# A change to a kernel

A Trainium2 kernel in raw Bass. Each change is traced through the code before it is run; then its result is given, and at the end why.

## The inputs

From the reference program:

~~~python
kernel_name = 'mk_cond_seq_d1_seqx_r8_391b67'
~~~

The reference program's inputs, by name, type and shape:

~~~text
x: float32 [128, 32, 128]
cond_1024: float32 [128, 128]
L0_cond_W_ada: float32 [128, 768]
L0_cond_b_ada: float32 [768]
L0_cond_Wq: float32 [128, 128]
L0_cond_bq: float32 [128]
L0_cond_Wk: float32 [128, 128]
L0_cond_bk: float32 [128]
L0_cond_Wv: float32 [128, 128]
L0_cond_bv: float32 [128]
L0_cond_Wo: float32 [128, 128]
L0_cond_bo: float32 [128]
L0_cond_W1: float32 [128, 512]
L0_cond_b1: float32 [512]
L0_cond_W2: float32 [512, 128]
L0_cond_b2: float32 [128]
~~~

## The kernel

This version passes the check below. Parts that the changes do not touch are left out, as marked.

~~~python
from contextlib import ExitStack
import concourse.bass as bass
from concourse import mybir
F32 = mybir.dt.float32
ALU = mybir.AluOpType
ACT = mybir.ActivationFunctionType
AX = mybir.AxisListType
class Step:
    def __init__(self, pair, parity):
        self.pair, self.parity = pair, parity
        self.t = pair * 2 + parity
    def plus(self, d):
        parity = (self.parity + d) % 2
        return Step(self.pair + (self.parity + d - parity) // 2, parity)
def dit_block(nc, x, cond, W_ada, b_ada, Wq, bq, Wk, bk, Wv, bv, Wo, bo, W1, b1, W2, b2, out):
    B, N, D = x.shape
    P = 128
    HD = 8
    H = D // HD
    Q4 = 4
    HQ = H // Q4
    FF = W1.shape[1]
    FC = FF // P
    GROUPS = B // Q4
    SB = 4
    T = SB * P
    NS = GROUPS // SB
    BS = SB * Q4
# ... lines 29 to 35 stand in the diff
        def sb(name, shape):
            return ctx.enter_context(nc.sbuf_tensor(name, shape, F32))
        def pb(name):
            return ctx.enter_context(nc.psum_tensor(name, [P, T], F32))
        def sem(name):
            return ctx.enter_context(nc.semaphore(name))
        x_sb = sb("x_sb", [P, NS * T])
        wada_sb = sb("wada_sb", [P, 6 * D])
        cond_sb = sb("cond_sb", [B, D])
        condT = sb("condT", [D, B])
# ... lines 46 to 54 stand in the diff
        bn = sb("bn", [P, GROUPS, 6])
        mean = [sb(f"mean{i}", [P, GROUPS]) for i in (1, 2)]
        rstd = [sb(f"rstd{i}", [P, GROUPS]) for i in (1, 2)]
        ln_dif, ln_m2, ln_sq, ln_var = (sb(n, [P, GROUPS]) for n in ("ln_dif", "ln_m2", "ln_sq", "ln_var"))
# ... lines 59 to 65 stand in the diff
        vexp = [sb(f"vexp{i}", [P, BS, Q4, HQ, VW]) for i in range(2)]
        smax = [sb(f"smax{i}", [P, H]) for i in range(2)]
        sdif = [sb(f"sdif{i}", [P, H * N]) for i in range(2)]
        prob = [sb(f"prob{i}", [P, H * N]) for i in range(2)]
        probT = [sb(f"probT{i}", [P, H * N]) for i in range(2)]
        rsum = [sb(f"rsum{i}", [P, H]) for i in range(2)]
        attn = [sb(f"attn{i}", [P, SB, D]) for i in range(2)]
        attnT = sb("attnT", [P, T])
        zT = sb("zT", [D, T])
        hid = sb("hid", [P, FC, T])
        ps_s = [pb("ps_s0"), pb("ps_s1")]
# ... lines 77 to 89 stand in the diff
        (q_ps, k_ps, v_ps, q_ready, k_ready, v_ready, vx_ready, vexp_ready) = map(sem, (
            "q_ps", "k_ps", "v_ps", "q_ready", "k_ready", "v_ready", "vx_ready", "vexp_ready"))
        kexp_in = [sem(f"kexp_in{i}") for i in range(2)]
        (s_ps, max_ready, dif_ready, prob_ready, probT_ps, probT_ready, o_ps, rsum_ready, attn_ready) = map(sem, (
            "s_ps", "max_ready", "dif_ready", "prob_ready", "probT_ps", "probT_ready", "o_ps", "rsum_ready",
            "attn_ready"))
        (attnT_ps, attnT_ready, wo_ps, z_ready, zT_ps, x2_ready) = map(sem, (
            "attnT_ps", "attnT_ready", "wo_ps", "z_ready", "zT_ps", "x2_ready"))
        (ff_ps, hid_ready, w2_ps, z2_ready, z2T_ps, y_ready, y_out) = map(sem, (
            "ff_ps", "hid_ready", "w2_ps", "z2_ready", "z2T_ps", "y_ready", "y_out"))
        def tokens(t):
            return x_sb[:, bass.ds(t * T, T)]
        def ada(r, t):
            return adaT[:, r, bass.ds(t * BS, BS)].unsqueeze(2).to_broadcast([D, BS, N])
        def per_batch(ap):
            return ap.rearrange("p (b q) -> p b q", q=N)
        def per_group(stat, t):
            return stat[:, bass.ds(t * SB, SB)].unsqueeze(2).to_broadcast([P, SB, D])
        SHIFT1, SCALE1, GATE1, SHIFT2, SCALE2, GATE2 = range(6)
        block = ctx.enter_context(nc.Block())
        def both_phases_loop(eng, body):
            body(Step(0, 0), True, False)
            with eng.Fori(0, (NS - 2) // 2) as i:
                body(Step(i, 1), False, False)
                body(Step(i + 1, 0), False, False)
# ... lines 115 to 142 stand in the diff
            with sp.Fori(0, NS) as t:
                sp.wait_ge(y_ready, t + 1 + FREE)
                sp.dma_start(out[bass.ds(t * BS, BS)].rearrange("(g b) q d -> (b q) g d", g=SB),
                             tokens(t).rearrange("p (g d) -> p g d", g=SB)).then_inc(y_out, 16)
# ... lines 147 to 169 stand in the diff
                nc.gpsimd.tensor_tensor(xn3, x3, per_group(mean[ln], s.t), ALU.subtract).then_inc(xn_sub, 1)
                pool.wait_ge(xn_sub, s.t + 1 + n)
                pool.wait_ge(consts_ready, 1)
                nc.gpsimd.tensor_tensor(xn3, xn3, per_group(rstd[ln], s.t), ALU.mult).then_inc(xn_ready, 1)
            def shift(s, ln):
                n = ln * NS
                pool.wait_ge(h_scaled, s.t + 1 + n)
                pool.wait_ge(consts_ready, 1)
                h = per_batch(hT[s.parity][:, :])
                nc.gpsimd.tensor_tensor(h, h, ada(SHIFT2 if ln else SHIFT1, s.t), ALU.add).then_inc(h_ready, 1)
# ... lines 180 to 192 stand in the diff
            for p in range(2):
# ... lines 194 to 231 stand in the diff
        def _(pe):
            for done in (attnT_ps, wo_ps, zT_ps, w2_ps, z2T_ps):
# ... lines 234 to 240 stand in the diff
                last.then_inc(xnT_ps, 1)
            def project(s, w, bank, done):
                nc.tensor.matmul(bank[:, :], w[:, :], hT[s.parity][:, :], start=True, stop=True).then_inc(done, 1)
            def scores(s, j):
                for b in range(Q4):
                    q = slice(j * P + b * N, j * P + (b + 1) * N)
                    last = nc.tensor.matmul(ps_s[j % 2][b * N:(b + 1) * N, :], qT[s.parity][:, q],
                                            kexp[s.parity][:, :, q], start=True, stop=True)
                last.then_inc(s_ps, 1)
            def prob_transposes(j):
                for g in range(HQ):
                    c = slice(g * P, (g + 1) * P)
                    last = nc.tensor.transpose(ps_p[j % 2][:, c], prob[j % 2][:, c], ident[:, :])
                last.then_inc(probT_ps, 1)
            def values(s, j):
                for b in range(Q4):
                    for g in range(HQ):
                        o = g * Q4 * VW
                        last = nc.tensor.matmul(ps_o[j % 2][b * N:(b + 1) * N, o:o + Q4 * VW],
                                                probT[j % 2][:, g * P + b * N:g * P + (b + 1) * N],
# ... lines 261 to 276 stand in the diff
            project(Step(0, 0), wq_sb, ps_m[0], q_ps)
# ... lines 278 to 298 stand in the diff
                        else:
                            pe.wait_ge(x2_ready, s.t - 1 + FREE)
                        xn_transposes(s.plus(1), 0)
                    if j == 1 and not final:
                        pe.wait_ge(h_scaled, s.t + 2)
                        project(s.plus(1), wq_sb, ps_m[0], q_ps)
                    if j == 2 and not final:
                        pe.wait_ge(q_ready, s.t + 2)
# ... lines 307 to 323 stand in the diff
                            pe.wait_ge(k_ready, 1)
# ... lines 325 to 331 stand in the diff
            def attn_transposes(s, k_read):
                pe.wait_ge(attn_ready, s.t * SB + SB)
                pe.wait_ge(k_ready, k_read)
                for j in range(SB):
                    last = nc.tensor.transpose(ps_m[1][:, j * P:(j + 1) * P], attn[s.parity][:, j, :], ident[:, :])
                last.then_inc(attnT_ps, 1)
            def out_project(s):
                pe.wait_ge(attnT_ready, s.t + 1)
                nc.tensor.matmul(ps_m[1][:, :], wo_sb[:, :], attnT[:, :], start=True, stop=True).then_inc(wo_ps, 1)
            def branch_transposes(s, v_read):
                pe.wait_ge(v_ready, v_read)
                pe.wait_ge(z_ready, s.t + 1 + FREE)
# ... lines 344 to 390 stand in the diff
        def _(act):
            act.dma_start(wada_sb[:, :], W_ada).then_inc(w_ada_in, 16)
            act.dma_start(cond_sb[:, :], cond).then_inc(w_ada_in, 16)
            for dst, src in ((wk_sb, Wk), (wq_sb, Wq), (wv_in, Wv)):
                act.dma_start(dst[:, :], src).then_inc(w_qkv_in, 16)
            act.dma_start(wo_sb[:, :], Wo).then_inc(w_late_in, 16)
# ... lines 397 to 417 stand in the diff
                if not early:
                    act.wait_ge(o_ps, s.t * SB - SB)
                rows = slice(h4 * N, (h4 + 1) * N)
                nc.scalar.activation(vexp[s.parity][rows, :, h4, :, 0:HD],
                                     vx[rows, :].rearrange("k (b g d) -> k b g d", b=BS, g=HQ),
# ... lines 423 to 428 stand in the diff
            def take_probT(n, j, early=False):
                act.wait_ge(probT_ps, n + 1)
# ... lines 431 to 449 stand in the diff
                    if j == 1 and not final:
# ... lines 451 to 478 stand in the diff
            steps = [0]
            def ln_link(instruction):
                steps[0] += 1
                instruction.then_inc(ln_step, 1)
                dve.wait_ge(ln_step, steps[0])
            def group_stats(t, j):
                nc.vector.bn_stats(bn[:, bass.ds(t * SB + j, 1), :],
                                   x_sb[:, bass.ds(t * T + j * D, D)]).then_inc(bn_done, 1)
            def combine(ln, c0, c1):
                c = slice(c0, c1)
                me, m2e, mo, m2o = (bn[:, c, i] for i in (1, 2, 4, 5))
                nc.vector.tensor_tensor(mean[ln][:, c], me, mo, ALU.add).then_inc(ln_step, 1)
                nc.vector.tensor_tensor(ln_dif[:, c], me, mo, ALU.subtract).then_inc(ln_step, 1)
                steps[0] += 2
                ln_link(nc.vector.tensor_tensor(ln_m2[:, c], m2e, m2o, ALU.add))
                nc.vector.tensor_scalar(mean[ln][:, c], mean[ln][:, c], 0.5, None, ALU.mult).then_inc(ln_step, 1)
                nc.vector.scalar_tensor_tensor(ln_sq[:, c], ln_dif[:, c], 0.25, ln_dif[:, c], ALU.mult,
                                               ALU.mult).then_inc(ln_step, 1)
                steps[0] += 2
                ln_link(nc.vector.tensor_scalar(ln_m2[:, c], ln_m2[:, c], 1.0 / D, EPS, ALU.mult, ALU.add))
                nc.vector.tensor_tensor(ln_var[:, c], ln_m2[:, c], ln_sq[:, c], ALU.add).then_inc(ln_ready, 1)
# ... lines 500 to 515 stand in the diff
                dve.wait_ge(s_ps, n + 1)
                if not early:
                    dve.wait_ge(dif_ready, n - 1)
                nc.vector.tensor_reduce(smax[j % 2][:, :], heads, axis=AX.X, op=ALU.max).then_inc(max_ready, 1)
                dve.wait_ge(max_ready, n + 1)
                if not early:
                    dve.wait_ge(prob_ready, n - 1)
                nc.vector.tensor_tensor(sdif[j % 2][:, :].rearrange("p (h k) -> p h k", h=H), heads,
                                        smax[j % 2][:, :].unsqueeze(2).to_broadcast([P, H, N]),
                                        ALU.subtract).then_inc(dif_ready, 1)
            def normalize_heads(s, j, n, early):
                heads = ps_o[j % 2][:, 0:H * VW].rearrange("p (h w) -> p h w", w=VW)
                dve.wait_ge(o_ps, n + 1)
                if not early:
                    dve.wait_ge(attn_ready, n - 1)
                nc.vector.reciprocal(rsum[j % 2][:, :].unsqueeze(2), heads[:, :, HD:VW]).then_inc(rsum_ready, 1)
                dve.wait_ge(rsum_ready, n + 1)
                if j == 0 and not early:
                    dve.wait_ge(attnT_ps, s.t - 1 + FREE)
                nc.vector.tensor_tensor(attn[s.parity][:, j, :].rearrange("p (h d) -> p h d", d=HD),
                                        heads[:, :, 0:HD], rsum[j % 2][:, :].unsqueeze(2).to_broadcast([P, H, HD]),
                                        ALU.mult).then_inc(attn_ready, 1)
            def gate(s, r, bias, bank, ps_done, zT_read, done):
                dve.wait_ge(ps_done, s.t + 1 + FREE)
                dve.wait_ge(zT_read, s.t + FREE)
                nc.vector.scalar_tensor_tensor(per_batch(zT[:, :]), per_batch(bank[:, :]), biasT[:, bias:bias + 1],
                                               ada(r, s.t), ALU.add, ALU.mult).then_inc(done, 1)
# ... lines 543 to 621 stand in the diff
_INS = ['x', 'cond_1024', 'L0_cond_W_ada', 'L0_cond_b_ada', 'L0_cond_Wq', 'L0_cond_bq', 'L0_cond_Wk', 'L0_cond_bk',
        'L0_cond_Wv', 'L0_cond_bv', 'L0_cond_Wo', 'L0_cond_bo', 'L0_cond_W1', 'L0_cond_b1', 'L0_cond_W2',
        'L0_cond_b2']
def kernel(**inputs):
    import numpy as _np
# ... lines 627 to 640 left out
~~~

## The check

Each version is built for the chip and then run in the instruction-level simulator with its race detector on. The run must end, and the outputs must be finite and agree with the reference within bounds. A version can fail by a data race, a semaphore race, a deadlock, NaN or inf, wrong values, a read of memory that it has not written, or a refusal by the build. The simulator fills memory that was never written with NaN and refuses most reads of bytes that still belong to an earlier tile.

## Change 1, to the kernel above

~~~diff
--- before.py
+++ after.py
@@ -29,7 +29,7 @@
     VW = HD + 1
     EPS = 1e-05
     SCALE = float(1.0 / (HD ** 0.5))
-    KINC = 16 * H
+    KINC = 16 * HQ
     FREE = 1
     assert N == 32 and D == P and B % (Q4 * SB) == 0 and NS % 2 == 0
     with ExitStack() as ctx:
@@ -46,9 +46,12 @@
         wq_sb, wk_sb, wv_in, wv_sb, wo_sb = (sb(n, [P, D]) for n in ("wq_sb", "wk_sb", "wv_in", "wv_sb", "wo_sb"))
         w1_sb = sb("w1_sb", [P, FF])
         w2_sb = sb("w2_sb", [P, FC * D])
-        bias_rows = sb("bias_rows", [P, P])
-        biasT = sb("biasT", [P, 15])
-        ADA_B, Q_B, K_B, O_B, F2_B, F1_B, V_B = 0, 6, 7, 8, 9, 10, 14
+        bias_rows = [sb(f"bias_rows{i}", [P, P]) for i in range(2)]
+        NB0, NB1 = 9, 2 + FC
+        biasT = sb("biasT", [P, NB0 + NB1])
+        ADA_B, Q_B, K_B, V_B, O_B, F2_B, F1_B = 0, 6, 7, 8, NB0, NB0 + 1, NB0 + 2
+        kmask = sb("kmask", [P, Q4])
+        kbias = sb("kbias", [P, Q4])
         adaT = sb("adaT", [D, 6, B])
         ident = sb("ident", [P, P])
         minus_half = sb("minus_half", [P, GROUPS])
@@ -59,7 +62,7 @@
         xn = [sb(f"xn{i}", [P, T]) for i in range(2)]
         hT = [sb(f"hT{i}", [D, T]) for i in range(2)]
         qT = [sb(f"qT{i}", [P, T]) for i in range(2)]
-        kT = [sb(f"kT{i}", [P, T]) for i in range(2)]
+        kTm = sb("kTm", [P, Q4, T])
         vT = sb("vT", [P, T])
         vx = sb("vx", [P, T])
         kexp = [sb(f"kexp{i}", [P, H, T]) for i in range(2)]
@@ -77,13 +80,14 @@
         ps_p = [pb("ps_p0"), pb("ps_p1")]
         ps_o = [pb("ps_o0"), pb("ps_o1")]
         ps_m = [pb("ps_m0"), pb("ps_m1")]
-        ps_ff = [ps_s[0], ps_s[1], ps_m[1], ps_o[1]]
+        ps_ff = [ps_s[0], ps_s[1], ps_o[1], ps_p[1]]
         x_in = [sem(f"x_in{t}") for t in range(NS)]
-        (w_ada_in, w_qkv_in, w_late_in, rows_in) = map(sem, ("w_ada_in", "w_qkv_in", "w_late_in", "rows_in"))
+        (w_ada_in, w_qkv_in, w_late_in) = map(sem, ("w_ada_in", "w_qkv_in", "w_late_in"))
+        rows_in = [sem(f"rows_in{i}") for i in range(2)]
         (rows_zero, id_zero, id_ready, consts_ready, kexp_zero, vexp_zero, vexp_ones, wv_ready) = map(sem, (
             "rows_zero", "id_zero", "id_ready", "consts_ready", "kexp_zero", "vexp_zero", "vexp_ones", "wv_ready"))
-        (setupT_ready, setupT_copied, ada_ps, ada_ready) = map(sem, (
-            "setupT_ready", "setupT_copied", "ada_ps", "ada_ready"))
+        (setupT_ready, setupT_copied, ada_ps, ada_ready, kmask_ready, kbias_ready, table_loaded) = map(sem, (
+            "setupT_ready", "setupT_copied", "ada_ps", "ada_ready", "kmask_ready", "kbias_ready", "table_loaded"))
         (bn_done, ln_step, ln_ready, rstd_ready, xn_sub, xn_ready) = map(sem, (
             "bn_done", "ln_step", "ln_ready", "rstd_ready", "xn_sub", "xn_ready"))
         (xnT_ps, h_scaled, h_ready) = map(sem, ("xnT_ps", "h_scaled", "h_ready"))
@@ -115,28 +119,36 @@
             body(Step(NS // 2 - 1, 1), False, True)
         @block.sync
         def _(sp):
-            for t in range(NS):
+            def load_x(t):
                 sp.dma_start(x_sb[:, t * T:(t + 1) * T].rearrange("p (g d) -> p g d", g=SB),
                              x[t * BS:(t + 1) * BS].rearrange("(g b) q d -> (b q) g d", g=SB)).then_inc(x_in[t], 16)
-                if t == 0:
-                    sp.wait_ge(rows_zero, 1)
-                    rows = [(b_ada, ADA_B, 6), (bq, Q_B, 1), (bk, K_B, 1), (bo, O_B, 1), (b2, F2_B, 1), (b1, F1_B, FC)]
-                    for src, r, n in rows:
-                        sp.dma_start(bias_rows[r:r + n, :], src.rearrange("(r p) -> r p", p=P)).then_inc(rows_in, 16)
-                    sp.dma_start(bias_rows[V_B:V_B + 1, :].rearrange("o (h g d) -> o h g d", h=Q4, g=HQ),
-                                 bv.rearrange("(o g h d) -> o h g d", o=1, g=HQ, h=Q4)).then_inc(rows_in, 16)
-            def expand_k(s):
+            def load_row(i, src, r, n):
+                sp.dma_start(bias_rows[i][r:r + n, :], src.rearrange("(r p) -> r p", p=P)).then_inc(rows_in[i], 16)
+            load_x(0)
+            sp.wait_ge(rows_zero, 2)
+            load_row(0, b_ada, ADA_B, 6)
+            load_row(0, bk, K_B, 1)
+            load_row(0, bq, Q_B, 1)
+            sp.dma_start(bias_rows[0][V_B:V_B + 1, :].rearrange("o (h g d) -> o h g d", h=Q4, g=HQ),
+                         bv.rearrange("(o g h d) -> o h g d", o=1, g=HQ, h=Q4)).then_inc(rows_in[0], 16)
+            load_x(1)
+            load_x(2)
+            load_row(1, bo, 0, 1)
+            load_row(1, b2, 1, 1)
+            load_row(1, b1, 2, FC)
+            for t in range(3, NS):
+                load_x(t)
+            def expand_k(s, early=False):
                 sp.wait_ge(k_ready, s.t + 1)
-                sp.wait_ge(s_ps, s.t * SB - SB)
-                for h in range(H):
-                    rows = slice(h * HD, (h + 1) * HD)
-                    sp.dma_start(kexp[s.parity][rows, h, :], kT[s.parity][rows, :]).then_inc(kexp_in[s.parity], 16)
+                if not early:
+                    sp.wait_ge(s_ps, s.t * SB - SB)
+                for g in range(HQ):
+                    rows = slice(g * Q4 * HD, (g + 1) * Q4 * HD)
+                    sp.dma_start(kexp[s.parity][rows, g * Q4:(g + 1) * Q4, :],
+                                 kTm[rows, :, :]).then_inc(kexp_in[s.parity], 16)
             for t in range(2):
-                sp.wait_ge(kexp_zero, t + 2)
-                sp.wait_ge(k_ready, t + 1)
-                for h in range(H):
-                    rows = slice(h * HD, (h + 1) * HD)
-                    sp.dma_start(kexp[t][rows, h, :], kT[t][rows, :]).then_inc(kexp_in[t], 16)
+                sp.wait_ge(kexp_zero, 2 * t + 2)
+                expand_k(Step(0, t), True)
             with sp.Fori(1, NS // 2) as i:
                 expand_k(Step(i, 0))
                 expand_k(Step(i, 1))
@@ -147,23 +159,21 @@
             sp.wait_ge(y_out, 16 * NS)
         @block.gpsimd
         def _(pool):
-            pool.memset(bias_rows[:, :], 0.0).then_inc(rows_zero, 1)
+            for i in range(2):
+                pool.memset(bias_rows[i][:, :], 0.0).then_inc(rows_zero, 1)
             pool.memset(ident[:, :], 0.0).then_inc(id_zero, 1)
             pool.memset(minus_half[:, :], -0.5).then_inc(consts_ready, 1)
             pool.wait_ge(id_zero, 1)
             pool.affine_select(out=ident[:, :], in_=ident[:, :], compare_op=ALU.not_equal, fill=1.0, base=0,
                                pattern=[[-1, P]], channel_multiplier=1).then_inc(id_ready, 1)
-            pool.wait_ge(w_qkv_in, 48)
-            pool.tensor_copy(wv_sb[:, :].rearrange("p (h g d) -> p h g d", h=Q4, g=HQ),
-                             wv_in[:, :].rearrange("p (g h d) -> p h g d", h=Q4, g=HQ)).then_inc(wv_ready, 1)
-            pool.memset(kexp[0][:, H // 2:H, :], 0.0).then_inc(kexp_zero, 1)
             def rstd_of(ln, c0, c1, count):
                 pool.wait_ge(ln_ready, count)
                 pool.tensor_tensor(rstd[ln][:, c0:c1], ln_var[:, c0:c1], minus_half[:, c0:c1],
                                    ALU.pow).then_inc(rstd_ready, 1)
-            def normalize(s, ln):
+            def normalize(s, ln, unused=False):
                 n = ln * NS
-                pool.wait_ge(xnT_ps, s.t - 1 + n)
+                if not unused:
+                    pool.wait_ge(xnT_ps, s.t - 1 + n)
                 pool.wait_ge(consts_ready, 1)
                 x3 = tokens(s.t).rearrange("p (g d) -> p g d", g=SB)
                 xn3 = xn[s.parity][:, :].rearrange("p (g d) -> p g d", g=SB)
@@ -180,13 +190,15 @@
             pool.wait_ge(consts_ready, 1)
             rstd_of(0, 0, SB, 1)
             pool.wait_ge(rstd_ready, 1)
-            x3 = tokens(0).rearrange("p (g d) -> p g d", g=SB)
-            xn3 = xn[0][:, :].rearrange("p (g d) -> p g d", g=SB)
-            nc.gpsimd.tensor_tensor(xn3, x3, per_group(mean[0], 0), ALU.subtract).then_inc(xn_sub, 1)
-            pool.wait_ge(xn_sub, 1)
-            nc.gpsimd.tensor_tensor(xn3, xn3, per_group(rstd[0], 0), ALU.mult).then_inc(xn_ready, 1)
+            normalize(Step(0, 0), 0, True)
+            pool.wait_ge(w_qkv_in, 48)
+            pool.tensor_copy(wv_sb[:, :].rearrange("p (h g d) -> p h g d", h=Q4, g=HQ),
+                             wv_in[:, :].rearrange("p (g h d) -> p h g d", h=Q4, g=HQ)).then_inc(wv_ready, 1)
             shift(Step(0, 0), 0)
-            rstd_of(0, SB, GROUPS, 2)
+            pool.memset(kexp[0][:, H // 2:H, :], 0.0).then_inc(kexp_zero, 1)
+            rstd_of(0, SB, 2 * SB, 2)
+            pool.wait_ge(rstd_ready, 2)
+            normalize(Step(0, 1), 0, True)
             for p in range(2):
                 pool.memset(vexp[p][:, :, :, :, :], 0.0).then_inc(vexp_zero, 1)
             pool.wait_ge(vexp_zero, 2)
@@ -194,38 +206,33 @@
                 for h4 in range(Q4):
                     pool.memset(vexp[p][32 * h4:32 * h4 + 32, :, h4, :, HD:VW], 1.0).then_inc(vexp_ones, 1)
             pool.wait_ge(vexp_ones, 2 * Q4)
-            pool.wait_ge(rstd_ready, 2)
-            x3 = tokens(1).rearrange("p (g d) -> p g d", g=SB)
-            xn3 = xn[1][:, :].rearrange("p (g d) -> p g d", g=SB)
-            nc.gpsimd.tensor_tensor(xn3, x3, per_group(mean[0], 1), ALU.subtract).then_inc(xn_sub, 1)
-            pool.wait_ge(xn_sub, 2)
-            nc.gpsimd.tensor_tensor(xn3, xn3, per_group(rstd[0], 1), ALU.mult).then_inc(xn_ready, 1)
-            pool.memset(kexp[1][:, :, :], 0.0).then_inc(kexp_zero, 1)
+            shift(Step(0, 1), 0)
+            rstd_of(0, 2 * SB, 3 * SB, 3)
+            pool.wait_ge(rstd_ready, 3)
             normalize(Step(1, 0), 0)
-            with pool.Fori(0, (NS - 4) // 2 + 0) as i:
-                for d in (1, 2):
-                    s = Step(i, 0).plus(d)
-                    shift(s, 0)
-                    normalize(s.plus(2), 0)
-            shift(Step(NS // 2 - 2, 1), 0)
-            normalize(Step(NS // 2 - 1, 1), 0)
+            rstd_of(0, 3 * SB, GROUPS, 4)
+            pool.wait_ge(rstd_ready, 4)
+            normalize(Step(1, 1), 0)
+            with pool.Fori(1, NS // 2 - 1) as i:
+                for parity in range(2):
+                    shift(Step(i, parity), 0)
+                    normalize(Step(i + 1, parity), 0)
             shift(Step(NS // 2 - 1, 0), 0)
             shift(Step(NS // 2 - 1, 1), 0)
-            rstd_of(1, 0, (NS - 2) * SB, 3)
-            pool.wait_ge(rstd_ready, 3)
+            rstd_of(1, 0, (NS - 2) * SB, 5)
+            pool.wait_ge(rstd_ready, 5)
             normalize(Step(0, 0), 1)
             normalize(Step(0, 1), 1)
             shift(Step(0, 0), 1)
-            rstd_of(1, (NS - 2) * SB, GROUPS, 4)
-            pool.wait_ge(rstd_ready, 4)
             normalize(Step(1, 0), 1)
-            with pool.Fori(0, (NS - 4) // 2) as i:
-                for d in (1, 2):
-                    s = Step(i, 0).plus(d)
-                    shift(s, 1)
-                    normalize(s.plus(2), 1)
-            shift(Step(NS // 2 - 2, 1), 1)
-            normalize(Step(NS // 2 - 1, 1), 1)
+            shift(Step(0, 1), 1)
+            rstd_of(1, (NS - 2) * SB, GROUPS, 6)
+            pool.wait_ge(rstd_ready, 6)
+            normalize(Step(1, 1), 1)
+            with pool.Fori(1, NS // 2 - 1) as i:
+                for parity in range(2):
+                    shift(Step(i, parity), 1)
+                    normalize(Step(i + 1, parity), 1)
             shift(Step(NS // 2 - 1, 0), 1)
             shift(Step(NS // 2 - 1, 1), 1)
         @block.tensor
@@ -234,7 +241,7 @@
                 pe.sem_inc(done, FREE)
             def xn_transposes(s, ln):
                 pe.wait_ge(xn_ready, s.t + 1 + ln * NS)
-                bank = ps_p[s.parity] if ln else ps_m[0]
+                bank = ps_p[0] if ln else ps_m[0]
                 for j in range(SB):
                     last = nc.tensor.transpose(bank[:, j * P:(j + 1) * P], xn[s.parity][:, j * P:(j + 1) * P],
                                                ident[:, :])
@@ -261,16 +268,22 @@
                                                 vexp[s.parity][:, j * Q4 + b, :, g, :], start=True, stop=True)
                 last.then_inc(o_ps, 1)
             pe.wait_ge(id_ready, 1)
-            pe.wait_ge(rows_in, 16 * 7)
-            nc.tensor.transpose(ps_m[0][:, 0:P], bias_rows[:, :], ident[:, :]).then_inc(setupT_ready, 1)
             pe.wait_ge(w_ada_in, 32)
             nc.tensor.transpose(ps_m[1][:, 0:P], cond_sb[:, :], ident[:, :]).then_inc(setupT_ready, 1)
-            pe.wait_ge(setupT_copied, 2)
-            for r in range(6):
-                bank, c = ps_o[r // 4], r % 4 * B
-                nc.tensor.matmul(bank[:, c:c + B], wada_sb[:, r * D:(r + 1) * D], condT[:, :],
+            pe.wait_ge(rows_in[0], 16 * 4)
+            nc.tensor.transpose(ps_p[0][:, 0:P], bias_rows[0][:, :], ident[:, :]).then_inc(setupT_ready, 1)
+            pe.wait_ge(setupT_copied, 1)
+            def condition(r, bank):
+                nc.tensor.matmul(bank[:, :B], wada_sb[:, r * D:(r + 1) * D], condT[:, :],
                                  start=True, stop=True).then_inc(ada_ps, 1)
+            condition(SCALE1, ps_o[0])
+            condition(SHIFT1, ps_o[1])
             xn_transposes(Step(0, 0), 0)
+            condition(GATE1, ps_s[0])
+            condition(SHIFT2, ps_s[1])
+            pe.wait_ge(ada_ready, 2)
+            condition(SCALE2, ps_o[0])
+            condition(GATE2, ps_o[1])
             pe.wait_ge(h_ready, 1)
             pe.wait_ge(w_qkv_in, 48)
             project(Step(0, 0), wk_sb, ps_m[1], k_ps)
@@ -278,21 +291,21 @@
             pe.wait_ge(wv_ready, 1)
             pe.wait_ge(q_ready, 1)
             project(Step(0, 0), wv_sb, ps_m[0], v_ps)
-            pe.wait_ge(kexp_in[0], KINC)
-            scores(Step(0, 0), 0)
+            pe.wait_ge(rows_in[1], 16 * 3)
+            nc.tensor.transpose(ps_p[1][:, 0:P], bias_rows[1][:, :], ident[:, :]).then_inc(setupT_ready, 1)
+            pe.wait_ge(ada_ready, 6)
+            pe.wait_ge(setupT_copied, 3)
+            pe.wait_ge(vexp_ones, 2 * Q4)
+            pe.wait_ge(w_late_in, 48)
             def attend(s, first, final):
                 for j in range(SB):
                     n = s.t * SB + j
-                    if j < SB - 1:
-                        if not (first and j == 0):
-                            pe.wait_ge(dif_ready, n)
-                        scores(s, j + 1)
-                    elif not final:
-                        nx = s.plus(1)
-                        pe.wait_ge(dif_ready, n)
-                        pe.wait_ge(q_ready, nx.t + 1)
-                        pe.wait_ge(kexp_in[nx.parity], (nx.pair + 1) * KINC)
-                        scores(nx, 0)
+                    if j == 0:
+                        pe.wait_ge(q_ready, s.t + 1)
+                        pe.wait_ge(kexp_in[s.parity], (s.pair + 1) * KINC)
+                    if not (first and j < 2):
+                        pe.wait_ge(dif_ready, n - 1)
+                    scores(s, j)
                     if j == 0 and not final:
                         if first:
                             pe.wait_ge(v_ready, 1)
@@ -307,17 +320,18 @@
                         project(s.plus(1), wv_sb, ps_m[0], v_ps)
                     if j == 3 and not first:
                         out_project(s.plus(-1))
-                    pe.wait_ge(prob_ready, n + 1)
+                    if not (first and j == 0):
+                        pe.wait_ge(prob_ready, n)
+                        if not (first and j < 3):
+                            pe.wait_ge(probT_ready, n - 2)
+                        prob_transposes((j - 1) % SB)
                     if not (first and j < 2):
+                        before = s if j > 1 else s.plus(-1)
                         pe.wait_ge(probT_ready, n - 1)
-                    prob_transposes(j)
-                    if not (first and j == 0):
-                        before = s if j else s.plus(-1)
-                        pe.wait_ge(probT_ready, n)
                         pe.wait_ge(vexp_ready, before.t * Q4 + Q4)
-                        if not (first and j < 3):
-                            pe.wait_ge(attn_ready, n - 2)
-                        values(before, (j - 1) % SB)
+                        if not (first and j < 4):
+                            pe.wait_ge(attn_ready, n - 3)
+                        values(before, (j - 2) % SB)
                     if j == 0 and not final:
                         pe.wait_ge(h_ready, s.t + 2)
                         if first:
@@ -325,7 +339,7 @@
                         else:
                             pe.wait_ge(z_ready, s.t - 1 + FREE)
                         project(s.plus(1), wk_sb, ps_m[1], k_ps)
-                    if j == 1 and not first:
+                    if j == 2 and not first:
                         attn_transposes(s.plus(-1), NS if final else s.t + 2)
                     if j == 3 and not first:
                         branch_transposes(s.plus(-1), NS if final else s.t + 2)
@@ -344,47 +358,59 @@
                 for j in range(SB):
                     last = nc.tensor.transpose(ps_m[0][:, j * P:(j + 1) * P], zT[:, j * P:(j + 1) * P], ident[:, :])
                 last.then_inc(zT_ps, 1)
-            pe.wait_ge(vexp_ones, 2 * Q4)
-            pe.wait_ge(w_late_in, 48)
             both_phases_loop(pe, attend)
+            def up(s, c, first):
+                if c == 0:
+                    pe.wait_ge(h_ready, s.t + 1 + NS)
+                if not first:
+                    pe.wait_ge(hid_ready, s.t * FC - FC + c + 1)
+                nc.tensor.matmul(ps_ff[c][:, :], w1_sb[:, c * P:(c + 1) * P], hT[s.parity][:, :],
+                                 start=True, stop=True).then_inc(ff_ps, 1)
             last_s = Step(NS // 2 - 1, 1)
+            s0 = Step(0, 0)
+            pe.wait_ge(prob_ready, GROUPS)
+            pe.wait_ge(probT_ready, GROUPS - 2)
+            prob_transposes(SB - 1)
+            pe.wait_ge(probT_ready, GROUPS - 1)
+            pe.wait_ge(attn_ready, GROUPS - 3)
+            values(last_s, SB - 2)
+            xn_transposes(s0, 1)
             pe.wait_ge(probT_ready, GROUPS)
             pe.wait_ge(attn_ready, GROUPS - 2)
             values(last_s, SB - 1)
+            pe.wait_ge(dif_ready, GROUPS)
+            up(s0, 0, True)
+            up(s0, 1, True)
             attn_transposes(last_s, NS)
+            up(s0, 2, True)
             out_project(last_s)
-            xn_transposes(Step(0, 0), 1)
+            up(s0, 3, True)
+            pe.wait_ge(h_scaled, NS + 1)
+            xn_transposes(s0.plus(1), 1)
             pe.wait_ge(x2_ready, NS - 1 + FREE)
             branch_transposes(last_s, NS)
-            def up(s, first):
-                pe.wait_ge(h_ready, s.t + 1 + NS)
-                for c in range(FC):
-                    if not first:
-                        pe.wait_ge(hid_ready, s.t * FC - FC + c + 1)
-                    nc.tensor.matmul(ps_ff[c][:, :], w1_sb[:, c * P:(c + 1) * P], hT[s.parity][:, :],
-                                     start=True, stop=True).then_inc(ff_ps, 1)
             def branch2_transposes(s):
-                pe.wait_ge(z2_ready, s.t + 1)
+                pe.wait_ge(z2_ready, s.t + 1 + FREE)
                 pe.wait_ge(x2_ready, NS + FREE)
                 pe.wait_ge(y_ready, s.t + FREE)
                 for j in range(SB):
                     last = nc.tensor.transpose(ps_m[0][:, j * P:(j + 1) * P], zT[:, j * P:(j + 1) * P], ident[:, :])
                 last.then_inc(z2T_ps, 1)
             def feed(s, first, final):
-                up(s, first)
                 if not first:
+                    for c in range(FC):
+                        up(s, c, False)
                     branch2_transposes(s.plus(-1))
-                if not final:
-                    if not first:
-                        pe.wait_ge(h_scaled, s.t + NS)
-                    xn_transposes(s.plus(1), 1)
+                    if not final:
+                        pe.wait_ge(h_scaled, s.t + 1 + NS)
+                        xn_transposes(s.plus(1), 1)
                 for c in range(FC):
                     pe.wait_ge(hid_ready, s.t * FC + c + 1)
+                    if c == 0 and not first:
+                        pe.wait_ge(z2_ready, s.t + FREE)
                     last = nc.tensor.matmul(ps_o[0][:, :], w2_sb[:, c * D:(c + 1) * D], hid[:, c, :],
                                             start=(c == 0), stop=(c == FC - 1))
                 last.then_inc(w2_ps, 1)
-            pe.wait_ge(z_ready, NS + FREE)
-            pe.wait_ge(attn_ready, GROUPS)
             both_phases_loop(pe, feed)
             branch2_transposes(last_s)
         @block.scalar
@@ -397,21 +423,28 @@
             act.dma_start(w1_sb[:, :], W1).then_inc(w_late_in, 16)
             act.dma_start(w2_sb[:, :].rearrange("p (c d) -> p c d", c=FC),
                           W2.rearrange("(c p) d -> p c d", p=P)).then_inc(w_late_in, 16)
+            act.wait_ge(consts_ready, 1)
+            nc.scalar.activation(prob[0][:, 0:1], minus_half[:, 0:1], ACT.Exp).then_inc(table_loaded, 1)
             def with_bias(dst, bank, r, done):
                 nc.scalar.activation(dst, bank[:, :], ACT.Identity, bias=biasT[:, r:r + 1]).then_inc(done, 1)
             def take_k(s, early=False):
                 act.wait_ge(k_ps, s.t + 1)
                 if not early:
-                    act.wait_ge(kexp_in[s.parity], s.pair * KINC)
-                with_bias(kT[s.parity][:, :], ps_m[1], K_B, k_ready)
+                    before = s.plus(-1)
+                    act.wait_ge(kexp_in[before.parity], (before.pair + 1) * KINC)
+                for h4 in range(Q4):
+                    last = nc.scalar.activation(kTm[:, h4, :], ps_m[1][:, :], ACT.Identity,
+                                                scale=kmask[:, h4:h4 + 1], bias=kbias[:, h4:h4 + 1])
+                last.then_inc(k_ready, 1)
             def take_q(s, early=False):
                 act.wait_ge(q_ps, s.t + 1)
                 if not early:
                     act.wait_ge(s_ps, s.t * SB - SB)
                 with_bias(qT[s.parity][:, :], ps_m[0], Q_B, q_ready)
-            def take_v(s):
+            def take_v(s, early=False):
                 act.wait_ge(v_ps, s.t + 1)
-                act.wait_ge(vx_ready, s.t)
+                if not early:
+                    act.wait_ge(vx_ready, s.t)
                 with_bias(vT[:, :], ps_m[0], V_B, v_ready)
             def place_v(s, h4, early=False):
                 act.wait_ge(vx_ready, s.t + 1)
@@ -423,6 +456,8 @@
                                      ACT.Copy).then_inc(vexp_ready, 1)
             def exps(n, j, early=False):
                 act.wait_ge(dif_ready, n + 1)
+                if early:
+                    act.wait_ge(table_loaded, 1)
                 if not early:
                     act.wait_ge(probT_ps, n - 1)
                 nc.scalar.activation(prob[j % 2][:, :], sdif[j % 2][:, :], ACT.Exp, scale=SCALE).then_inc(prob_ready, 1)
@@ -431,19 +466,24 @@
                 if not early:
                     act.wait_ge(o_ps, n - 1)
                 nc.scalar.activation(probT[j % 2][:, :], ps_p[j % 2][:, :], ACT.Copy).then_inc(probT_ready, 1)
+            def gelu(s, c, first):
+                act.wait_ge(ff_ps, s.t * FC + c + 1)
+                if not first:
+                    act.wait_ge(w2_ps, s.t + FREE)
+                nc.scalar.activation(hid[:, c, :], ps_ff[c][:, :], ACT.Gelu,
+                                     bias=biasT[:, F1_B + c:F1_B + c + 1]).then_inc(hid_ready, 1)
             def take_attnT(t):
                 act.wait_ge(attnT_ps, t + 1 + FREE)
                 act.wait_ge(wo_ps, t + FREE)
                 nc.scalar.activation(attnT[:, :], ps_m[1][:, :], ACT.Copy).then_inc(attnT_ready, 1)
-            act.wait_ge(setupT_copied, 1)
+            act.wait_ge(kbias_ready, 1)
             s0 = Step(0, 0)
             take_k(s0, True)
             take_q(s0, True)
+            take_v(s0, True)
             act.wait_ge(vexp_zero, 2)
-            take_v(s0)
             for h4 in range(Q4):
                 place_v(s0, h4, True)
-            exps(0, 0, True)
             def attend(s, first, final):
                 for j in range(SB):
                     n = s.t * SB + j
@@ -451,28 +491,29 @@
                         take_q(s.plus(1), first)
                     if j == 2 and not final:
                         take_v(s.plus(1))
-                    take_probT(n, j, first and j < 2)
+                    if not (first and j == 0):
+                        take_probT(n - 1, (j - 1) % SB, first and j < 3)
                     if j == 3 and not final:
                         place_v(s.plus(1), 0, first)
                         place_v(s.plus(1), 1, first)
-                    if not (final and j == SB - 1):
-                        exps(n + 1, j + 1, first and j == 0)
+                    exps(n, j, first and j < 2)
                     if j == 0 and not final:
-                        take_k(s.plus(1), first)
-                    if j == 1 and not first:
+                        take_k(s.plus(1))
+                    if j == 2 and not first:
                         take_attnT(s.t - 1)
                     if j == 3 and not final:
                         place_v(s.plus(1), 2, first)
                         place_v(s.plus(1), 3, first)
             both_phases_loop(act, attend)
-            take_attnT(NS - 1)
+            take_probT(GROUPS - 1, SB - 1)
+            for c in range(FC):
+                if c == 2:
+                    take_attnT(NS - 1)
+                gelu(s0, c, True)
             def gelus(s, first, final):
-                for c in range(FC):
-                    act.wait_ge(ff_ps, s.t * FC + c + 1)
-                    if not first:
-                        act.wait_ge(w2_ps, s.t + FREE)
-                    nc.scalar.activation(hid[:, c, :], ps_ff[c][:, :], ACT.Gelu,
-                                         bias=biasT[:, F1_B + c:F1_B + c + 1]).then_inc(hid_ready, 1)
+                if not first:
+                    for c in range(FC):
+                        gelu(s, c, False)
             both_phases_loop(act, gelus)
         @block.vector
         def _(dve):
@@ -500,16 +541,17 @@
             def scale_h(s, ln, early=False):
                 n = ln * NS
                 dve.wait_ge(xnT_ps, s.t + 1 + n)
-                if ln:
+                if ln and not early:
                     dve.wait_ge(ff_ps, s.t * FC - FC)
                 elif not early:
                     dve.wait_ge(v_ps, s.t - 1)
-                bank = ps_p[s.parity] if ln else ps_m[0]
+                bank = ps_p[0] if ln else ps_m[0]
                 nc.vector.tensor_tensor(per_batch(hT[s.parity][:, :]), per_batch(bank[:, :]),
                                         ada(SCALE2 if ln else SCALE1, s.t), ALU.mult).then_inc(h_scaled, 1)
-            def v_blocks(s):
+            def v_blocks(s, early=False):
                 dve.wait_ge(v_ready, s.t + 1)
-                dve.wait_ge(vexp_ready, s.t * Q4)
+                if not early:
+                    dve.wait_ge(vexp_ready, s.t * Q4)
                 nc.vector.transpose(vx[:, :], vT[:, :]).then_inc(vx_ready, 1)
             def less_max(n, j, early=False):
                 heads = ps_s[j % 2][:, :].rearrange("p (h k) -> p h k", h=H)
@@ -543,79 +585,100 @@
             def add_branch(s, ps_done, done):
                 dve.wait_ge(ps_done, s.t + 1 + FREE)
                 nc.vector.tensor_tensor(tokens(s.t), ps_m[0][:, :], tokens(s.t), ALU.add).then_inc(done, 1)
-            for done in (x2_ready, z_ready, y_ready):
+            for done in (x2_ready, z_ready, z2_ready, y_ready):
                 dve.sem_inc(done, FREE)
-            dve.memset(kexp[0][:, 0:H // 2, :], 0.0).then_inc(kexp_zero, 1)
+            def stats_of(t):
+                for j in range(SB):
+                    group_stats(t, j)
             dve.wait_ge(x_in[0], 16)
-            for j in range(SB):
-                group_stats(0, j)
+            stats_of(0)
             dve.wait_ge(bn_done, SB)
             combine(0, 0, SB)
+            dve.wait_ge(id_ready, 1)
+            nc.vector.tensor_reduce(kmask[:, :], ident[:, :].rearrange("p (g h d) -> p h g d", g=HQ, h=Q4),
+                                    axis=AX.XY, op=ALU.add).then_inc(kmask_ready, 1)
             dve.wait_ge(setupT_ready, 1)
-            nc.vector.tensor_copy(biasT[:, :], ps_m[0][:, 0:15]).then_inc(setupT_copied, 1)
+            nc.vector.tensor_copy(condT[:, :], ps_m[1][:, 0:P]).then_inc(setupT_copied, 1)
             dve.wait_ge(setupT_ready, 2)
-            nc.vector.tensor_copy(condT[:, :], ps_m[1][:, 0:P]).then_inc(setupT_copied, 1)
+            nc.vector.tensor_copy(biasT[:, 0:NB0], ps_p[0][:, 0:NB0]).then_inc(setupT_copied, 1)
             dve.wait_ge(setupT_copied, 2)
-            for r in range(6):
-                bank, c = ps_o[r // 4], r % 4 * B
-                dve.wait_ge(ada_ps, 4 if r < 4 else 6)
-                nc.vector.tensor_scalar(adaT[:, r, :], bank[:, c:c + B], biasT[:, ADA_B + r:ADA_B + r + 1],
+            dve.wait_ge(kmask_ready, 1)
+            nc.vector.tensor_scalar(kbias[:, :], kmask[:, :], biasT[:, K_B:K_B + 1], None, ALU.mult).then_inc(
+                kbias_ready, 1)
+            def take_condition(count, r, bank):
+                dve.wait_ge(ada_ps, count)
+                nc.vector.tensor_scalar(adaT[:, r, :], bank[:, :B], biasT[:, ADA_B + r:ADA_B + r + 1],
                                         1.0 if r in (SCALE1, SCALE2) else 0.0, ALU.add, ALU.add).then_inc(ada_ready, 1)
-            dve.wait_ge(ada_ready, 6)
+            take_condition(1, SCALE1, ps_o[0])
+            take_condition(2, SHIFT1, ps_o[1])
+            dve.wait_ge(ada_ready, 2)
             scale_h(Step(0, 0), 0, True)
-            for t in range(1, NS):
-                dve.wait_ge(x_in[t], 16)
-            with dve.Fori(1, NS) as t:
-                for j in range(SB):
-                    group_stats(t, j)
-            dve.wait_ge(bn_done, GROUPS)
-            combine(0, SB, GROUPS)
-            v_blocks(Step(0, 0))
-            less_max(0, 0, True)
+            dve.memset(kexp[0][:, 0:H // 2, :], 0.0).then_inc(kexp_zero, 1)
+            dve.wait_ge(x_in[1], 16)
+            stats_of(1)
+            dve.wait_ge(bn_done, 2 * SB)
+            dve.wait_ge(rstd_ready, 1)
+            combine(0, SB, 2 * SB)
+            take_condition(3, GATE1, ps_s[0])
+            take_condition(4, SHIFT2, ps_s[1])
+            take_condition(5, SCALE2, ps_o[0])
+            take_condition(6, GATE2, ps_o[1])
+            dve.wait_ge(setupT_ready, 3)
+            nc.vector.tensor_copy(biasT[:, NB0:NB0 + NB1], ps_p[1][:, 0:NB1]).then_inc(setupT_copied, 1)
+            v_blocks(Step(0, 0), True)
+            for p in range(2):
+                dve.memset(kexp[1][:, p * H // 2:(p + 1) * H // 2, :], 0.0).then_inc(kexp_zero, 1)
             def attend(s, first, final):
                 for j in range(SB):
                     n = s.t * SB + j
-                    if not (final and j == SB - 1):
-                        less_max(n + 1, j + 1, first and j == 0)
+                    less_max(n, j, first and j < 2)
                     if j == 0 and not final:
                         scale_h(s.plus(1), 0, first)
                     if j == 3 and not first:
                         gate(s.plus(-1), GATE1, O_B, ps_m[1], wo_ps, zT_ps, z_ready)
-                    if not (first and j == 0):
-                        before = s if j else s.plus(-1)
-                        normalize_heads(before, (j - 1) % SB, n - 1, first and j < 3)
+                    if not (first and j < 2):
+                        normalize_heads(s if j > 1 else s.plus(-1), (j - 2) % SB, n - 2, first)
                     if j == 2 and not final:
                         v_blocks(s.plus(1))
                     if j == 3 and not first:
                         add_branch(s.plus(-1), zT_ps, x2_ready)
                         dve.wait_ge(x2_ready, s.t + FREE)
-                        for g in range(SB):
-                            group_stats(s.plus(-1).t, g)
+                        stats_of(s.plus(-1).t)
+                    if first:
+                        for t in ((2,), (3, 4), (5, 6), (7,))[j]:
+                            dve.wait_ge(x_in[t], 16)
+                            stats_of(t)
+                        if j == 0:
+                            dve.wait_ge(bn_done, 3 * SB)
+                            dve.wait_ge(rstd_ready, 2)
+                            combine(0, 2 * SB, 3 * SB)
+                        if j == 3:
+                            dve.wait_ge(bn_done, GROUPS)
+                            dve.wait_ge(rstd_ready, 3)
+                            combine(0, 3 * SB, GROUPS)
                     if final and j == 0:
                         dve.wait_ge(bn_done, GROUPS + (NS - 2) * SB)
-                        dve.wait_ge(rstd_ready, 2)
+                        dve.wait_ge(rstd_ready, 4)
                         combine(1, 0, (NS - 2) * SB)
             both_phases_loop(dve, attend)
             last_s = Step(NS // 2 - 1, 1)
+            normalize_heads(last_s, SB - 2, GROUPS - 2, False)
+            scale_h(Step(0, 0), 1, True)
             normalize_heads(last_s, SB - 1, GROUPS - 1, False)
             gate(last_s, GATE1, O_B, ps_m[1], wo_ps, zT_ps, z_ready)
-            scale_h2_first = Step(0, 0)
-            dve.wait_ge(xnT_ps, 1 + NS)
-            nc.vector.tensor_tensor(per_batch(hT[0][:, :]), per_batch(ps_p[0][:, :]), ada(SCALE2, 0),
-                                    ALU.mult).then_inc(h_scaled, 1)
+            scale_h(Step(0, 1), 1, True)
             add_branch(last_s, zT_ps, x2_ready)
             dve.wait_ge(x2_ready, NS + FREE)
-            for g in range(SB):
-                group_stats(last_s.t, g)
+            stats_of(last_s.t)
             dve.wait_ge(bn_done, 2 * GROUPS)
-            dve.wait_ge(rstd_ready, 3)
+            dve.wait_ge(rstd_ready, 5)
             combine(1, (NS - 2) * SB, GROUPS)
             def feed(s, first, final):
                 if not first:
                     gate(s.plus(-1), GATE2, F2_B, ps_o[0], w2_ps, z2T_ps, z2_ready)
                     add_branch(s.plus(-1), z2T_ps, y_ready)
-                if not final:
-                    scale_h(s.plus(1), 1)
+                    if not final:
+                        scale_h(s.plus(1), 1)
             both_phases_loop(dve, feed)
             gate(last_s, GATE2, F2_B, ps_o[0], w2_ps, z2T_ps, z2_ready)
             add_branch(last_s, z2T_ps, y_ready)
~~~

### Trace

1. Hunks in order.
 - `KINC` becomes 16*HQ = 64.
 - `bias_rows` is split in two and `biasT` renumbered. `kmask` and `kbias` are new, and `kT` pairs become a single `kTm` [P,4,512].
 - `ps_ff` now uses ps_s0, ps_s1, ps_o1, ps_p1. `rows_in` is split, and `table_loaded` and the k semaphores are added.
 - SP: loads are reordered, `expand_k` issues four DMAs, and its early wait is `kexp_zero >= 2*t + 2`.
 - Pool: setup order, `rstd_of` in pieces, and the kexp[1] memset is gone.
 - PE: setup, scores/transposes/values staggered by one and two, `up` split, new tail.
 - ACT: exp preload, masked `take_k`, shifted `take_probT`, `gelu`.
 - DVE: kmask/kbias, six conditions, kexp[0] and kexp[1] memsets, shifted `normalize_heads`, stats in the first step, new tail.
 Sizes: B = 128, GROUPS = 32, NS = 8, T = 512, H = 16, FC = 4.

2. Space and bias layout. `kTm` adds 4 KiB and `bias_rows` 512 B. The large buffers (kexp 64 KiB, vexp 18 KiB, x_sb 16 KiB, kTm and hid 8 KiB each) leave the total far under the limit. Rows 0-8 go to `biasT[:, 0:9]`. Rows bo, b2 and b1 land at columns 9, 10 and 11-14, matching O_B, F2_B and F1_B. `rows_zero` 2 precedes every row DMA.

3. Is the masked K right? `kmask[p,h]` sums ident over g and d, so it is 1 where (p%32)//8 == h. `kTm[:,h4]` is k*mask + mask*bk. The DMA for g fills heads 4g..4g+3 on partitions 32g..32g+31; only the head's own 8 rows are nonzero. Values agree with the old expansion. A [P,1] scale and bias are legal on ScalarE.

4. Can `take_k` overwrite `kTm` under a DMA? For step 1 it waits `kexp_in[0] >= 64`, all four DMAs. For step 4 it waits `kexp_in[1] >= 128`. Expansion of step 5 needs k_ready 6, so no later increment can fill that count. Closed.

5. Setup PSUM. ps_m[1] holds condT; PE waits `setupT_copied` 1 before anything else goes there. ps_o0/1 are reused for SCALE2/GATE2 after `ada_ready` 2. ps_s0/1 and ps_o are free for attention after `ada_ready` 6, and ps_p0/1 after `setupT_copied` 3. The first Exp writes prob[0] column 0; `exps(0)` waits `table_loaded`.

6. The `kexp_zero` count. SP for t = 0 waits 2. It means two increments on kexp[0]: Pool's `pool.memset(kexp[0][:, H // 2:H, :], 0.0)` and DVE's `dve.memset(kexp[0][:, 0:H // 2, :], 0.0)`. DVE then makes two more on the same semaphore for kexp[1]. Does anything put Pool's memset before DVE's third increment?
 - Pool issues it after `shift(Step(0, 0), 0)`, whose h_ready 1 releases PE. What follows on Pool is rstd_ready 2, xn_ready 2, vexp_zero, vexp_ones.
 - DVE before kexp[1] waits id_ready, setupT_ready 1 to 3, kmask_ready, ada_ps up to 6, xnT_ps 1, rstd_ready 1, x_in[1] and v_ready 1.
 - v_ready 1 comes from `take_v(s0, True)`, which sits before `act.wait_ge(vexp_zero, 2)`. Its v_ps needs wv_ready, q_ready 1 and h_ready 1, all signalled before Pool's memset completes.
 - setupT_ready 3 needs only rows_in[1] and those same waits; PE's vexp_ones wait comes after it.
 No chain from Pool's kexp[0] memset reaches DVE's kexp[1] memsets.

7. Consequence. `kexp_zero >= 2` can be met by DVE's kexp[0] and first kexp[1] increments with Pool's half of kexp[0] still being written. SP would then issue the g = 2, 3 DMAs into heads 8-15 beside that memset. In the old code the third increment was Pool's own, after its first, and also after DVE's memset through ln_ready, so count 2 was unambiguous. In probable timing Pool's 4096-element memset ends before the k, q and v projections, four masked activations, two more activations and a DVE memset. Values would then come out right, but the order is not enforced. For t = 1, count 4 is the full total and is sound.

8. Attention in steady state, n = 9 (s = 2, j = 1). `scores` waits dif_ready 8, so score 7 left ps_s[1]. `prob_transposes` of 8 waits prob_ready 9 and probT_ready 7, so block 6 left ps_p[0]. `values` of 7 waits probT_ready 8 and attn_ready 6, so block 5 left ps_o[1]. ACT's `take_probT(8)` waits o_ps 7, so values 6 has read probT[0]. At first, j = 0..3 skip only slots never used. At n = 4 attn_ready 1 frees ps_o[0].

9. ps_m[1] sharing: k project at j = 0 waits the gate of s-2, attn transposes at j = 2 wait k_ready s+2, out_project at j = 3 waits attnT_ready. Attn block 4s-1 is normalized at n = 4s+1, before the j = 2 transposes need it, so no cycle forms.

10. Pool setup and loop: normalize(2) waits xnT_ps 1, normalize(3) 2, loop trips shift 2..5 and normalize 4..7, then shifts 6 and 7. rstd 3 needs ln_ready 3 from DVE's first j = 0, after `scale_h` of step 1, so Pool's preceding shift can pass.

11. Tail. up 0/1 wait dif_ready 32. up 2 on ps_o1 follows attn_ready 32 in `attn_transposes`. up 3 on ps_p1 follows probT_ready 32. ACT takes attnT after gelu 1, and PE needs only up 0 and 1 before it. In feed s = 1, w2 waits z2_ready 2, the gate of step 0 with FREE. `scale_h(2)` waits ff_ps 4. `branch2_transposes` uses s.t+1+FREE, matching the new `sem_inc`. No cycle or stale count appears.

12. Weighing. Bank reuse, counts and arithmetic hold where printed. The one fault is step 6: two engines' increments share `kexp_zero`, and an unordered later one can satisfy SP's first wait. A check by ordering would report the wait as ambiguous, before any wrong value. The associated DMA/memset overlap is the same fault seen as data. The forecast is a semaphore race, with a pass possible if the detector judges only the observed order.

Verdict before the run: it fails with a semaphore race (chance of passing: 36 in 100).

### Result

The version failed with a semaphore race.

~~~text
SemaphoreRace: DVE (I-1694) increments semaphore 117:kexp_zero from 2 to 3 and is not ordered after SP (I-69)'s wait for it >= 2, which can be met by Pool (I-161) (incremented it to 2) and also by this update: on hardware the wait may pass after either.
~~~

## Trying a fix

Step 6 found it: DVE (I-1694) is a `kexp[1]` memset taking `kexp_zero` from 2 to 3, SP (I-69) the t = 0 wait, Pool (I-161) the counted memset. A repair must order that update after Pool's; one DVE wait does so.

~~~diff
--- before.py
+++ after.py
@@ -627,4 +627,5 @@
             nc.vector.tensor_copy(biasT[:, NB0:NB0 + NB1], ps_p[1][:, 0:NB1]).then_inc(setupT_copied, 1)
             v_blocks(Step(0, 0), True)
+            dve.wait_ge(kexp_zero, 2)
             for p in range(2):
                 dve.memset(kexp[1][:, p * H // 2:(p + 1) * H // 2, :], 0.0).then_inc(kexp_zero, 1)
~~~

Before the new wait only DVE's and Pool's `kexp[0]` memsets can raise `kexp_zero`, so 2 means both. The third and fourth increments then follow both increments that SP counts. Pool needs only `h_scaled` 1, `rstd_ready` 1 and the loads first, all independent of this wait, so no cycle forms. The remaining risk is a second fault later in the attention or tail, which this stop hid; the printed counts there hold. Chance of passing: 80 in 100.

The patched version passed the check.

The run confirms the added wait, in the simulator only, not on a chip. It cures the fault, but DVE's `kexp[1]` memsets can no longer overlap Pool's `kexp[0]` memset, an order the data do not need. The forecast's "Pool needs only" is false: `rstd_of` also waits for DVE's `ln_ready` 1. That comes earlier on DVE, so no cycle forms. Its "must" is too strict: ordering the update after SP's wait, or giving the `kexp[1]` memsets a semaphore of their own, would also meet the rule.

## Why change 1 failed

For a wait for at least a count, an increment it did not count but that can stand in for one it counted must be ordered after the wait or after the increments it counted; the message reports the lack of order after the wait. Before the change, Pool's program order and DVE's `ln_ready` put the third increment behind both counted ones.

A chip could be harmed. By the code, Pool's zeros could land over K. Likely timing hides this, and no chip run is shown.

The trace in hindsight. Step 6 decided it: its list of DVE's waits before the `kexp[1]` memsets showed none that leads back to Pool's `kexp[0]` memset, and step 7 named the substitution. The message confirms step 7's guess that Pool's increment came before DVE's update from 2 to 3 in this run. A clause of step 6 is false: it says `q_ready` 1 is signalled before Pool's memset completes, but it is ACT's increment, and nothing orders it before or after that memset. Its conclusion holds, because `q_ready` 1 does not depend on the memset. The pass of the patched version bears out steps 4, 5 and 8 to 11, whose lines it leaves as they were, for the simulator only. Step 8's "slots never used" holds for attention only: the setup used those PSUM banks, and the waits in step 5 free them. Step 2's space claim listed only the large buffers, with no full total. Step 7's likely timing was an estimate.

To carry over. When work behind a shared counting semaphore moves to another engine, list every increment and ask, for each wait below the final total, whether a later one can stand in for one the wait means. If nothing orders it after the wait, or after the increments that the wait counts, the count does not say which work finished.
